# A change to a kernel

A Trainium2 kernel in raw Bass. Each change is traced through the code before it is run; then its result is given, and at the end why.

## The inputs

From the reference program:

~~~python
kernel_name = 'mk_lm_tower_d1_tok_ids256_r4_29ecfe'
~~~

The reference program's inputs, by name, type and shape:

~~~text
x: int32 [32, 128]
fside_BS_outcomes: float32 [32, 128]
fside_BS_timestamps: float32 [32, 128]
L0_tok_h_q: float32 [25000, 64]
L0_tok_W_o: float32 [1]
L0_tok_W_dt: float32 [1]
L0_tok_W_proj_w: float32 [64, 66]
L0_tok_W_proj_b: float32 [64]
L0_tok_ln_g: float32 [64]
L0_tok_ln_b: float32 [64]
L0_attn_Wks: float32 [8, 64, 32]
L0_attn_Wqs: float32 [8, 64, 32]
L0_attn_Wvs: float32 [8, 64, 64]
L0_attn_Wo: float32 [8, 64, 64]
L0_ffn_W_gat: float32 [64, 16]
L0_ffn_att_src: float32 [4, 4]
L0_ffn_att_dst: float32 [4, 4]
L0_ffn_b_gat: float32 [16]
L0_ffn_ln_gamma: float32 [16]
L0_ffn_ln_beta: float32 [16]
L0_ffn_W1: float32 [4, 64, 128]
L0_ffn_b1: float32 [4, 128]
L0_ffn_W2: float32 [4, 128, 64]
L0_ffn_b2: float32 [4, 64]
L0_ffn_edge_index: int32 [2, 262144]
~~~

## The kernel

This version passes the check below. Parts that the changes do not touch are left out, as marked.

~~~python
from contextlib import ExitStack
import concourse.bass as bass
from concourse import mybir
P = 128
N_TOK, D, N_Q = 4096, 64, 25000
NT = N_TOK // P
TG = 4
NG = NT // TG
GW = TG * P
H, K = 8, 32
FEATS = D + 3
NE_EXP, HEADS, HID = 4, 4, 128
N_EDGES = 262144
EC = N_EDGES // P
CW = 256
SW = 132
PITCH = 2 * P * SW
GROUPS = 4
GC = SW // GROUPS
OH = 64
N_CHUNK = EC // CW
LOCAL_BITS = 11
BLOCK_BITS = 7
KEPT = EC // 2
CHUNK_BITS = 8
ALL_BITS = CHUNK_BITS + 7
CL_BASE = float(1 << 24)
BAD = float(1 << 25)
LAST = float(N_TOK - 1)
ROW = HEADS + HEADS * NE_EXP
NS = HEADS * (1 + NE_EXP)
SROW = HEADS + NS
LOW = -1e30
LN_EPS = 1e-5
ATT_EPS = 1e-9
OOB = 1e6
N_VAR = 3 * NG + 1
ACT_TURN = GROUPS + 3
EXPERTS_FIRST, EXPERTS_COUNTING, EXPERTS_SCANNING = 6, 5, 3
HIST_TURNS = 3
FIRST_PULLED = 24
TURNS = 2 * (ALL_BITS - CHUNK_BITS)
TURN_AT = {23: (1,), 24: (3,), 25: (4,), 26: (5,), 27: (6,), 28: (8,), 29: (9,), 30: (10,), 31: (11, 12, 13)}
TURN_AT_GROUP = {6: 2, 7: 7}
COUNTS_GROUP = 5
RESULT_VEC, RESULT_POOL = ((0, 14), (14, 23)), (23, 32)
SORTED_BATCH = 21
CHUNK_AT = {21: (0,), 22: (1,), 24: (4,), 25: (5,), 26: (6,), 28: (9,), 29: (10, 11), 30: (12,)}
CHUNK_AT_GROUP = {6: (2,), 7: (7, 8)}
FIRST_FILLS, FILLS = (1, 2), (1, 2, 2, 2, 4, 4, 0, 0)
VEC_HIST = 5
VEC_SORT = 92
VEC_TURN = 70
F32 = mybir.dt.float32
BF16 = mybir.dt.bfloat16
I32 = mybir.dt.int32
ALU = mybir.AluOpType
ACT = mybir.ActivationFunctionType
X = mybir.AxisListType.X
C_ID, C_TRI, C_ONE, C_ID1, C_TRI1, C_SIGN = (P * n for n in range(6))
C_WIDTH = 5 * P + 8
B_G, B_B, B_SRC, B_DST, B_GAT, B_LG, B_LB, B_B2 = 0, 64, 128, 144, 160, 176, 192, 208
B_WO, B_WDT = 464, 465
B_WIDTH = 466
class Own:
    def __init__(self, eng, sem, before=0, turn=None, per_turn=0):
        self.eng, self.sem, self.n, self.before, self.turn, self.per_turn = eng, sem, 0, before, turn, per_turn
    def did(self, ins):
        ins.then_inc(self.sem, 1)
        self.n += 1
    def settle(self):
        at = self.before + self.n
        self.eng.wait_ge(self.sem, at if self.turn is None else self.turn * self.per_turn + at)
def every(turn, per_turn, n):
    return turn * per_turn + n
def build(nc, A, out):
    with ExitStack() as ctx:
        def sb(name, shape, dt=F32):
            return ctx.enter_context(nc.sbuf_tensor(name, shape, dt))
        def sem(name):
            return ctx.enter_context(nc.semaphore(name))
# ... lines 82 to 85 left out
        key_b = sb("key_b", [P, EC])
        h2 = sb("h2", [P, NT, D])
        tab = sb("tab", [P, NT, ROW])
        a_dst = sb("a_dst", [P, NT, HEADS])
# ... lines 90 to 102 left out
        def cut(shape, dt=F32, rows=P):
            n = 1
            for s in shape:
                n *= s
            words = n if dt != BF16 else n // 2
            v = arena[0:rows, used[0]:used[0] + words]
            used[0] += words
# ... lines 110 to 112 left out
            if len(shape) > 1:
                names = "abcd"[:len(shape)]
                v = v.rearrange(f"p ({' '.join(names)}) -> p {' '.join(names)}", **dict(zip(names, shape)))
            return v
        emb = cut([NT, D])
        cat_t = cut([N_TOK], rows=FEATS)
        h1 = cut([NT, D])
        exp_kq, relu_kq = cut([4, GW]), cut([4, GW])
        kq = cut([4, GW])
        vals = cut([2, H, D + 1])
        att = cut([2, 4, 2, P])
        w_tok = cut([D], rows=FEATS)
        w_kq = cut([4 * P], rows=D)
# ... lines 126 to 134 left out
        agg, agg2 = (cut([NT, HEADS * NE_EXP]) for _ in range(2))
        used[0] = 0
        oh_lo, oh_hi = cut([OH, CW], BF16), cut([OH, CW], BF16)
        after_hot = used[0]
        used[0] = 0
        seg = cut([SW, SROW])
        e_ad_at = used[0]
        e_ad, e_val, e_new, e_w, e_a = (cut([HEADS, SW]) for _ in range(5))
        ad_at = cut([SW, HEADS])
        assert used[0] <= after_hot
        used[0] = after_hot
        rows = cut([SW, ROW])
        assert used[0] <= ffn_at
        assert NT * SROW <= 2 * HEADS * SW
        carried = arena[:, e_ad_at:e_ad_at + NT * SROW].rearrange("p (t s) -> p t s", t=NT)
        clamped = rows.rearrange("p f r -> p (f r)")[:, 0:NT * SROW].rearrange("p (t s) -> p t s", t=NT)
        cen = sb("cen", [P, TG, D])
        sq = sb("sq", [P, TG, D])
        x2 = sb("x2", [P, TG, D])
        stat = sb("stat", [P, 4, TG])
        half = sb("half", [P, NT])
        feats = sb("feats", [NT, 2, P])
        q_idx = sb("q_idx", [P, NT], I32)
        q_f = sb("q_f", [P, NT])
        nv = sb("nv", [P, 2, 4, D])
        att_den = sb("att_den", [P, 2, H])
        prod = sb("prod", [P, TG, HEADS * NE_EXP])
        ck = [sb("ck0", [P, CW]), sb("ck1", [P, CW])]
        wk = sb("wk", [P, SW])
        ki = sb("ki", [P, CW], I32)
        ti = sb("ti", [P, CW], I32)
        si = sb("si", [P, CW], I32)
        tb, lb = sb("tb", [P, CW], BF16), sb("lb", [P, CW], BF16)
        dst_f = sb("dst_f", [P, SW])
        same = sb("same", [P, SW])
        mirror = sb("mirror", [P, CW])
        pen = sb("pen", [P, SW])
        hist = sb("hist", [P, NT])
        hist64 = sb("hist64", [OH, OH])
        clamped64 = sb("clamped64", [OH, OH])
        pos = sb("pos", [P, 4, NT])
        i_start, i_end = sb("i_start", [P, NT], I32), sb("i_end", [P, NT], I32)
        nonempty = sb("nonempty", [P, NT])
        i_first = sb("i_first", [P, 1], I32)
        ad_first = sb("ad_first", [P, HEADS])
        ends = sb("ends", [P, 4, NS])
        chain = sb("chain", [P, 9, P])
        carry = sb("carry", [P, SROW])
        i_carry = sb("i_carry", [P, 1], I32)
        new_m = sb("new_m", [P, NT, HEADS])
        fade = sb("fade", [P, 2, NT, HEADS])
        ps = ctx.enter_context(nc.psum_tensor("ps", [P, 8, 512], F32))
        d_tab = nc.dram_tensor("d_tab", [N_TOK, ROW], F32).ap()
        d_blocks = nc.dram_tensor("d_blocks", [P, EC], F32).ap()
        d_keys = nc.dram_tensor("d_keys", [N_CHUNK * PITCH], F32).ap()
        d_ad = nc.dram_tensor("d_ad", [P * SW, HEADS], F32).ap()
        d_adrow = nc.dram_tensor("d_adrow", [N_TOK, HEADS], F32).ap()
        d_carry = nc.dram_tensor("d_carry", [N_TOK, SROW], F32).ap()
        d_seg = nc.dram_tensor("d_seg", [P * SW, SROW], F32).ap()
        made = {}
        def S(name):
            if name not in made:
                made[name] = sem(name)
            return made[name]
        block = ctx.enter_context(nc.Block())
        tall = lambda ap, n: ap.unsqueeze(len(ap.shape)).to_broadcast(list(ap.shape) + [n])
        def sign(k):
            return const[:, C_SIGN + k - CHUNK_BITS + 1:C_SIGN + k - CHUNK_BITS + 2]
        def number(eng, which):
            eng.wait_ge(S("n_turns_set"), 4)
            return eng.value_load(n_turns[0:1, which:which + 1], min_val=1,
                                  max_val=(N_CHUNK, N_CHUNK, 2 * N_CHUNK, 2)[which])
        def further(eng, which, body, first=1):
            turns = number(eng, which)
            with eng.If(turns > first):
                with eng.Fori(first, turns) as i:
                    body(i)
        order = ["vo", ("turn", 0), ("token", 0)]
        for g in range(NG):
            order += [("x_t", g)] + [("kq", g, m) for m in range(4)]
            if g == COUNTS_GROUP:
                order += ["counts"]
            if g in TURN_AT_GROUP:
                order += [("chunk", TURN_AT_GROUP[g])]
            if g < NG - 1:
                order += [("turn", g + 1), ("token", g + 1)]
            for b in range(TG * g, TG * g + 2):
                order += [("values", b)] + [("chunk", m) for m in TURN_AT.get(b, ())]
            if g:
                order += [("x2_t", g - 1), ("nodes", g - 1)]
            for b in range(TG * g + 2, TG * g + TG):
# ... lines 226 to 230 left out
        def gated(TT, tiles, own):
            t = slice(*tiles)
            y4 = y_exp[:, t].rearrange("p t (e d) -> p t e d", e=NE_EXP)
            own.did(TT(y4, y4, tall(gate[:, 8:12, t].rearrange("p e t -> p t e"), D), ALU.mult))
            for x in range(NE_EXP):
                own.settle()
                ins = TT(h2[:, t], h2[:, t], y4[:, :, x, :], ALU.add)
                if x < NE_EXP - 1:
                    own.did(ins)
            return ins
        @block.sync
        def _(sp):
# ... lines 243 to 268 left out
            def wait(name, value):
                sp.wait_ge(S(name), value)
                sp.sem_inc(S("sync_passed"), 1)
            def store_chunk(i):
                wait("chunk_sorted", every(i, 1, 1))
                sp.dma_start(d_keys[bass.ds(i * PITCH, P * CW)].rearrange("(p f) -> p f", p=P), ck[1][:])\
                  .then_inc(S("keys_stored"), 16)
            def window(i, later):
                if later:
                    wait("window_read", every(i, 1, 0))
                sp.dma_start(wk[:], d_keys[bass.ds(i * (P * SW), P * SW)].rearrange("(p f) -> p f", p=P))\
                  .then_inc(S("window_in"), 16)
                if not later:
                    sp.wait_ge(S("tab_written"), 16)
                    sp.dma_start(last_row[:], d_tab[N_TOK - 1:N_TOK, :].to_broadcast([P, ROW])).then_inc(S("last_row_in"), 16)
# ... lines 284 to 302 left out
            window(0, False)
            further(sp, 2, lambda i: window(i, True))
            view = out.rearrange("b s d -> s b d")
            for n, (a, b) in enumerate(RESULT_VEC):
                sp.wait_ge(S("result"), n + 1)
                sp.dma_start(view[:, a:b], h2[:, a:b, :]).then_inc(S("stored"), 16)
            a, b = RESULT_POOL
            sp.wait_ge(S("result_pool"), 1)
            sp.dma_start(view[:, a:b], h2[:, a:b, :]).then_inc(S("stored"), 16)
            sp.wait_ge(S("stored"), 16 * (len(RESULT_VEC) + 1))
        @block.gpsimd
        def _(pool):
            pool.memset(half[:], -0.5).then_inc(S("half_set"), 1)
            pool.wait_ge(S("idx_ready"), 1)
            def embeddings(g):
                for t in range(TG * g, TG * g + TG):
                    pool.indirect_dma_start(out=emb[:, t, :], out_offset=None, in_=A["h_q"],
                                            in_offset=bass.IndirectOffsetOnAxis(q_idx[:, t:t + 1], 0))\
                        .then_inc(S(f"emb_in{g}"), 16)
            n_pow = 0
            def rsqrt():
                nonlocal n_pow
                n_pow += 1
                pool.wait_ge(S("var_ready"), n_pow)
                pool.tensor_tensor(stat[:, 2, :], stat[:, 1, :], half[:, 0:TG], ALU.pow).then_inc(S("rstd_ready"), 1)
            def mask(b):
                pool.wait_ge(S("att_ready"), b + 1)
                v = att[:, b % 2].rearrange("p j m s -> p (j m) s")
                pool.affine_select(out=v, in_=v, compare_op=ALU.is_ge, fill=0.0, base=0,
                                   pattern=[[0, H], [1, P]], channel_multiplier=-1).then_inc(S("masked"), 1)
# ... lines 333 to 353 left out
                def wait(name, value):
                    pool.wait_ge(S(name), value)
                    pool.sem_inc(S("pool_passed"), 1)
# ... lines 357 to 381 left out
                                            in_offset=bass.IndirectOffsetOnAxis(i_end[:, t:t + 1], 0))\
                        .then_inc(S(f"pulled_in{t // FIRST_PULLED}"), 16)
                wait("turn_done", every(i, 1, 1))
            window(0)
            further(pool, 2, window)
            pool.wait_ge(S("gates_ready"), 1)
            gated(pool.tensor_tensor, RESULT_POOL, Own(pool, S("pool_end"))).then_inc(S("result_pool"), 1)
        @block.scalar
        def _(act):
            act.wait_ge(S("abs_ready"), 1)
            act.activation(feats[:, 1, :], feats[:, 1, :], ACT.Ln, bias=1.0).then_inc(S("logged"), 1)
            done = 0
            def evacuate(item, *jobs):
                nonlocal done
                done += 1
                assert nth[item] == done, item
                act.wait_ge(S("bank_filled"), done)
                for out_, func, view in jobs:
                    last = act.activation(out_, view(ps[:, (done - 1) % 2, :]), func)
                last.then_inc(S("bank_read"), 1)
            whole = lambda v: v
            lower = lambda v: v[0:D, :]
            def token_part(g):
                evacuate(("turn", g), (cat_t[0:D, g * GW:(g + 1) * GW], ACT.Copy, lower))
                evacuate(("token", g), (h1[:, TG * g:TG * g + TG, :], ACT.Copy,
                                        lambda v: v[:, 0:TG * D].rearrange("p (t d) -> p t d", t=TG)))
            def node_part(g):
                evacuate(("x2_t", g), (x2_t[0:D, g * GW:(g + 1) * GW], ACT.Copy, lower))
                evacuate(("nodes", g), (tab[:, TG * g:TG * g + TG, HEADS:ROW], ACT.Copy,
                                        lambda v: v[:, 0:64].rearrange("p (t c) -> p t c", t=TG)))
            def turned(m):
                evacuate(("chunk", m), (mirror[:], ACT.Copy, lambda v: v[:, 0:CW]))
            evacuate("vo", (w_vo, ACT.Copy, lower))
            token_part(0)
            for g in range(NG):
                evacuate(("x_t", g), (x_t, ACT.Copy, lower))
                for m in range(4):
                    if g and m == 0:
                        act.wait_ge(S("kq_ready"), 4 * g)
                    evacuate(("kq", g, m), (relu_kq[:, m, :], ACT.Relu, whole), (exp_kq[:, m, :], ACT.Exp, whole))
                if g == COUNTS_GROUP:
                    evacuate("counts", (counts_row[:], ACT.Copy, lambda v: v[0:1, 0:3 * P]))
                if g in TURN_AT_GROUP:
                    turned(TURN_AT_GROUP[g])
                if g < NG - 1:
                    token_part(g + 1)
                for b in range(TG * g, TG * g + TG):
                    act.wait_ge(S("att_out"), b + 1)
                    if b >= 2:
                        act.wait_ge(S("av_out"), b - 1)
                    act.activation(att[:, b % 2], ps[:, 4:8, 0:2 * P].rearrange("p j (m s) -> p j m s", m=2),
                                   ACT.Copy).then_inc(S("att_ready"), 1)
                    if b == 0:
                        act.wait_ge(S("ones_set"), 1)
                    evacuate(("values", b), (vals[:, b % 2, :, 0:D], ACT.Copy, lambda v: v.rearrange("p (h e) -> p h e", h=H)))
                    for m in TURN_AT.get(b, ()):
                        turned(m)
                    if g and b == TG * g + 1:
                        node_part(g - 1)
            node_part(NG - 1)
            turned(14)
            def experts():
                for g in range(NG):
                    for x in range(NE_EXP):
                        if g and x == 0:
                            act.wait_ge(S("y_out"), 2 * g)
                        evacuate(("hidden", g, x), (hid[:, x, :], ACT.Gelu, whole))
                        if x % 2:
                            yield
                    for n in range(2 * g, 2 * g + 2):
                        act.wait_ge(S("y_out"), n + 1)
                        act.activation(y_exp[:, 2 * n:2 * n + 2, :], ps[:, 4 + n % 2, :].rearrange("p (t c) -> p t c", t=2),
                                       ACT.Copy).then_inc(S("y_read"), 1)
                        yield
            expert_work = experts()
            def window(i, first=False):
                for q in range(GROUPS):
                    if first and q:
                        for _ in range(EXPERTS_SCANNING if q < GROUPS - 1 else 4 * NG):
                            next(expert_work, None)
                    act.wait_ge(S("shift_ready"), every(i, GROUPS, q + 1))
                    c = slice(q * GC, (q + 1) * GC)
                    act.activation(e_a[:, :, c], e_a[:, :, c], ACT.Exp)
                    act.activation(e_w[:, :, c], e_w[:, :, c], ACT.Exp).then_inc(S("act_scan"), 1)
                act.wait_ge(S("chain_shift"), every(i, 1, 1))
                act.activation(chain[0:NS, 4:6, :], chain[0:NS, 4:6, :], ACT.Exp).then_inc(S("act_scan"), 1)
                if first:
                    act.wait_ge(S("fade_shift"), 1)
                    act.activation(fade[:], fade[:], ACT.Exp).then_inc(S("faded"), 1)
                for n in range(2):
                    act.wait_ge(S("fade_shift"), every(i, 2, 2 + n))
                    act.activation(fade[:], fade[:], ACT.Exp).then_inc(S("act_scan"), 1)
            for _ in range(EXPERTS_FIRST + HIST_TURNS * EXPERTS_COUNTING):
                next(expert_work)
            window(0, True)
            further(act, 2, window)
            act.wait_ge(S("var_ready"), N_VAR)
            act.activation(gate[:, 2, :], gate[:, 1, :], ACT.Sqrt).then_inc(S("root_ready"), 1)
            act.wait_ge(S("soft_shift"), 1)
            act.activation(gate[:, 8:12, :], gate[:, 8:12, :], ACT.Exp).then_inc(S("soft_exp"), 1)
        @block.tensor
        def _(pe):
# ... lines 484 to 486 left out
            def bank(item):
                nonlocal done
                done += 1
                assert nth[item] == done, item
                if done > 2:
                    pe.wait_ge(S("bank_read"), done - 2)
                return ps[:, (done - 1) % 2, :]
            def copied(item):
                pe.wait_ge(S("bank_read"), nth[item])
            to = bank("vo")
            for h in range(H):
                last = pe.matmul(to[0:D, h * D:(h + 1) * D], w_vt[:, h * D:(h + 1) * D], w_o[:, h * D:(h + 1) * D],
                                 start=True, stop=True)
            last.then_inc(S("bank_filled"), 1)
            def turn(item, tile_of):
                to = bank(item)
                for k in range(TG):
                    last = pe.transpose(to[0:D, k * P:(k + 1) * P], tile_of(k), ident)
                last.then_inc(S("bank_filled"), 1)
            def token_part(g, between=None):
                pe.wait_ge(S(f"emb_in{g}"), 16 * TG)
                turn(("turn", g), lambda k: emb[:, TG * g + k, :])
                if between is not None:
                    weigh(between)
                if g == 0:
                    pe.wait_ge(S("cat_rows"), 32)
                copied(("turn", g))
                to = bank(("token", g))
                for k in range(TG):
                    t = TG * g + k
                    last = pe.matmul(to[:, k * D:(k + 1) * D], cat_t[:, t * P:(t + 1) * P], w_tok, start=True, stop=True)
                last.then_inc(S("bank_filled"), 1)
            def node_part(g, between=None):
                pe.wait_ge(S("x2_ready"), g + 1)
                turn(("x2_t", g), lambda k: x2[:, k, :])
                if between is not None:
                    weigh(between)
                copied(("x2_t", g))
                to = bank(("nodes", g))
                for k in range(TG):
                    t = TG * g + k
                    last = pe.matmul(to[:, 16 * k:16 * k + 16], x2_t[0:D, t * P:(t + 1) * P], w_gat[:], start=True, stop=True)
                last.then_inc(S("bank_filled"), 1)
            def weigh(b):
                pe.wait_ge(S("masked"), b + 1)
                copied(("values", b))
                if b:
                    pe.wait_ge(S("av_read"), b)
                for h in range(H):
                    j, m = h % 4, h // 4
                    last = pe.matmul(ps[:, 2 + m, j * (D + 1):(j + 1) * (D + 1)], att[:, b % 2, j, m, :],
                                     vals[:, b % 2, h, :], start=True, stop=True)
                last.then_inc(S("av_out"), 1)
            def chunk_turn(m):
                n = (m + 1) // 2
                pe.wait_ge(S("to_columns" if m % 2 else "to_rows"), n)
                to = bank(("chunk", m))
                source = 0 if m % 2 else n % 2
                for q in range(2):
                    last = pe.transpose(to[:, q * P:(q + 1) * P], ck[source][:, q * P:(q + 1) * P], ident)
                last.then_inc(S("bank_filled"), 1)
            def chunk_turns(i):
                for n in range(1, ALL_BITS - CHUNK_BITS + 1):
                    for ready, done_, bank_, source in (("to_columns", "in_columns", 6, 0), ("to_rows", "in_rows", 7, n % 2)):
                        pe.wait_ge(S(ready), every(i, 7, n))
                        for q in range(2):
                            last = pe.transpose(ps[:, bank_, q * P:(q + 1) * P], ck[source][:, q * P:(q + 1) * P], ident)
                        last.then_inc(S(done_), 1)
            def features_turn(g):
                pe.wait_ge(S("xa_ready"), g + 1)
                turn(("x_t", g), lambda k: h2[:, TG * g + k, :])
            token_part(0)
            features_turn(0)
            for g in range(NG):
                copied(("x_t", g))
                for m in range(4):
                    pe.matmul(bank(("kq", g, m)), w_kq[:, m * P:(m + 1) * P], x_t, start=True, stop=True)\
                      .then_inc(S("bank_filled"), 1)
                if g == COUNTS_GROUP:
# ... lines 566 to 573 left out
                if g < NG - 1:
                    token_part(g + 1, TG * g - 1 if g else None)
                else:
                    weigh(TG * g - 1)
                pe.wait_ge(S("kq_ready"), 4 * (g + 1))
                for b in range(TG * g, TG * g + TG):
# ... lines 580 to 582 left out
                    for m in range(2):
                        for j in range(4):
                            last = pe.matmul(ps[:, 4 + j, m * P:(m + 1) * P], kq[32 * j:32 * j + 32, m, k * P:(k + 1) * P],
                                             kq[32 * j:32 * j + 32, 2 + m, k * P:(k + 1) * P], start=True, stop=True)
                    last.then_inc(S("att_out"), 1)
                    pe.matmul(bank(("values", b)), x_t[:, k * P:(k + 1) * P], w_vo, start=True, stop=True)\
                      .then_inc(S("bank_filled"), 1)
                    if b in TURN_AT:
                        chunk_turn(TURN_AT[b][0])
                    if g and k == 1:
                        node_part(g - 1, b - 1)
                        continue
                    if k == TG - 1 and g < NG - 1:
                        features_turn(g + 1)
                    if k:
# ... lines 598 to 600 left out
            chunk_turn(13)
            node_part(NG - 1)
            chunk_turn(14)
            def count(ready, columns, done_, value):
                pe.wait_ge(S(ready), value)
                for f in range(columns):
                    last = pe.matmul(ps[0:OH, 2, 0:OH], oh_lo[:, :, f], oh_hi[:, :, f], start=f == 0, stop=f == columns - 1)
                last.then_inc(S(done_), 1)
            def spread(source, c, low, high):
                v = source[:].rearrange("p (t b) -> p b t", b=2)
                pe.matmul(ps[:, 3, c:c + NT], low, v[:, 0, :], start=True, stop=False)
                return pe.matmul(ps[:, 3, c:c + NT], high, v[:, 1, :], start=False, stop=True)
            def experts():
                pe.wait_ge(S("x2_ones"), 1)
                for g in range(NG):
                    for x in range(NE_EXP):
                        pe.matmul(bank(("hidden", g, x)), w_hid[:, x * HID:(x + 1) * HID], x2_t[:, g * GW:(g + 1) * GW],
                                  start=True, stop=True).then_inc(S("bank_filled"), 1)
                        if x % 2:
                            yield
                    copied(("hidden", g, NE_EXP - 1))
                    for q in range(2):
                        n = 2 * g + q
                        if n >= 2:
                            pe.wait_ge(S("y_read"), n - 1)
                        for k in range(2):
                            for x in range(NE_EXP):
                                last = pe.matmul(ps[:, 4 + n % 2, k * 256 + x * D:k * 256 + (x + 1) * D],
                                                 hid[:, x, (2 * q + k) * P:(2 * q + k + 1) * P],
                                                 w_outp[:, x * D:(x + 1) * D], start=True, stop=True)
                        last.then_inc(S("y_out"), 1)
                        yield
            def window(i, between=None):
                count("onehots2", SW, "counted2", every(i, 1, 1))
                pe.wait_ge(S("hist_ready"), every(i, 1, 1))
                lows = slice(0, OH)
                spread(hist64, 0, ident[lows, :], ident1[lows, :])
                spread(hist64, 64, tri[lows, :], tri1[lows, :])
                spread(hist64, 96, ones[lows, :], ones[lows, :]).then_inc(S("cum_out"), 1)
                if between:
                    between()
                pe.wait_ge(S("ends_ready"), every(i, 1, 1))
                for q in range(4):
                    last = pe.transpose(ps[0:NS, 6, q * P:(q + 1) * P], ends[:, q, :], ident)
                last.then_inc(S("ends_turned"), 1)
                pe.wait_ge(S("chain_ready"), every(i, 1, 1))
                for q, row in enumerate((0, 1, 8)):
                    last = pe.transpose(ps[:, 7, q * P:(q + 1) * P], chain[:, row, :], ident)
                last.then_inc(S("carry_out"), 1)
            def between():
                for i in range(HIST_TURNS):
                    for _ in range(EXPERTS_COUNTING):
                        next(expert_work)
                    count("onehots", CW, "counted", i + 1)
                further(pe, 0, lambda i: count("onehots", CW, "counted", every(i, 1, 1)), HIST_TURNS)
                pe.wait_ge(S("clamped_ready"), 1)
                spread(clamped64, 128, ident[0:OH, :], ident1[0:OH, :]).then_inc(S("clamped_out"), 1)
                for _ in expert_work:
                    pass
            pe.wait_ge(S("att_ready"), NT)
            expert_work = experts()
            further(pe, 1, chunk_turns)
            for _ in range(EXPERTS_FIRST):
                next(expert_work)
            window(0, between)
            further(pe, 2, window)
        @block.vector
        def _(dve):
            own = Own(dve, S("vec_step"))
            def then(ins):
                own.did(ins)
                own.settle()
            TT, TS, STT = dve.tensor_tensor, dve.tensor_scalar, dve.scalar_tensor_tensor
            dve.wait_ge(S("idx_in"), 16)
            then(dve.tensor_copy(q_f[:], q_idx[:]))
            then(TS(q_f[:], q_f[:], 0.0, float(N_Q - 1), ALU.max, ALU.min))
            dve.tensor_copy(q_idx[:], q_f[:]).then_inc(S("idx_ready"), 1)
            then(dve.memset(cat_t[D:FEATS, :], 1.0))
            dve.memset(counts[:], 0.0)
            dve.wait_ge(S("feats_in"), 32)
            STT(feats[:, 1, :], feats[:, 1, :], -1.0, feats[:, 1, :], ALU.mult, ALU.max).then_inc(S("abs_ready"), 1)
            dve.wait_ge(S("par_in"), 16)
            then(TS(feats[:, 0, :], feats[:, 0, :], par[0:NT, B_WO:B_WO + 1], -5.0, ALU.mult, ALU.max))
            TS(feats[:, 0, :], feats[:, 0, :], 5.0, None, ALU.min).then_inc(S("feats_done"), 1)
            dve.wait_ge(S("logged"), 1)
            then(TS(feats[:, 1, :], feats[:, 1, :], par[0:NT, B_WDT:B_WDT + 1], -5.0, ALU.mult, ALU.max))
            TS(feats[:, 1, :], feats[:, 1, :], 5.0, None, ALU.min).then_inc(S("feats_done"), 1)
            dve.memset(vals[:, :, :, D:D + 1], 1.0).then_inc(S("ones_set"), 1)
            def edge_keys():
                own = Own(dve, S("key_step"))
                def then(ins):
                    own.did(ins)
                    own.settle()
# ... lines 694 to 721 left out
            def step(source, target, w, mirrored, steps):
                d = w // 2
                hi = source[:, :, w - 1:d - 1:-1] if mirrored and d > 1 else source[:, :, d:w]
                if steps.n:
                    steps.settle()
                TT(target[:, :, 0:d], source[:, :, 0:d], hi, ALU.min)
                steps.did(TT(target[:, :, d:w], source[:, :, 0:d], hi, ALU.max))
            def merges(levels, width, start, steps):
                src, dst = (key_a, key_b) if start is key_a else (key_b, key_a)
                for k in levels:
                    for j in range(k - 1, -1, -1):
                        w = 2 << j
                        blocks = [v[:, 0:width].rearrange("p (b w) -> p b w", w=w) for v in (src, dst)]
                        step(*blocks, w, j == k - 1, steps)
                        src, dst = dst, src
                        yield
                assert src is key_a
                steps.settle()
            def local_sort():
# ... lines 741 to 753 left out
                for j in range(BLOCK_BITS - 2, -1, -1):
# ... lines 755 to 757 left out
                    yield
                assert src is key_b
                yield from merges(range(BLOCK_BITS + 1, LOCAL_BITS), KEPT, key_b, steps)
            making, sorting_steps = edge_keys(), local_sort()
            def fill(n):
                for _ in range(n):
                    if next(making, True) is True:
                        next(sorting_steps, None)
            n_var = 0
            def normalise(x, o, last=None):
                nonlocal n_var
                then(dve.tensor_reduce(stat[:, 0, :], x, X, ALU.add))
                then(TS(stat[:, 0, :], stat[:, 0, :], -1.0 / D, None, ALU.mult))
                then(TT(cen[:], x, tall(stat[:, 0, :], D), ALU.add))
                then(TT(sq[:], cen[:], cen[:], ALU.mult))
                then(dve.tensor_reduce(stat[:, 3, :], sq[:], X, ALU.add))
                TS(stat[:, 1, :], stat[:, 3, :], 1.0 / D, LN_EPS, ALU.mult, ALU.add).then_inc(S("var_ready"), 1)
                n_var += 1
                if n_var > 2:
                    fill(1)
                dve.wait_ge(S("rstd_ready"), n_var)
                ins = TT(o, cen[:], tall(stat[:, 2, :], D), ALU.mult)
                if last:
                    ins.then_inc(S(last), 1)
                else:
                    then(ins)
            def across(c, n, mid):
                return par[:, c:c + n].unsqueeze(1).to_broadcast([P, mid, n])
            def token_part(g):
                dve.wait_ge(S("bank_read"), nth[("token", g)])
                t = slice(TG * g, TG * g + TG)
                normalise(h1[:, t, :], sq[:])
                then(TT(sq[:], sq[:], across(B_G, D, TG), ALU.mult))
                own.did(TT(h1[:, t, :], sq[:], across(B_B, D, TG), ALU.add))
                own.settle()
                normalise(h1[:, t, :], h2[:, t, :], "xa_ready")
            def features(g):
                for m in range(4):
                    dve.wait_ge(S("bank_read"), nth[("kq", g, m)])
                    STT(kq[:, m, :], exp_kq[:, m, :], 1.0, relu_kq[:, m, :], ALU.min, ALU.add).then_inc(S("kq_ready"), 1)
            def attended(b):
                dve.wait_ge(S("av_out"), b + 1)
                av = ps[:, 2:4, 0:4 * (D + 1)].rearrange("p m (j e) -> p m j e", j=4)
                d0, d1 = (att_den[:, q, :].rearrange("p (m j) -> p m j", m=2) for q in range(2))
                then(TS(d0, av[:, :, :, D], ATT_EPS, None, ALU.add))
                then(dve.reciprocal(d1, d0))
                dve.tensor_tensor(nv[:], av[:, :, :, 0:D], tall(d1, D), ALU.mult).then_inc(S("av_read"), 1)
                dve.wait_ge(S("av_read"), b + 1)
                then(dve.tensor_reduce(h2[:, b, :], nv[:].rearrange("p m j e -> p e (m j)"), X, ALU.add))
                own.did(TT(h2[:, b, :], h2[:, b, :], h1[:, b, :], ALU.add))
            def second_norm(g):
                own.settle()
                normalise(h2[:, TG * g:TG * g + TG, :], x2[:], "x2_ready")
            def node_part(g):
                t = slice(TG * g, TG * g + TG)
                dve.wait_ge(S("bank_read"), nth[("nodes", g)])
                for c, o in ((B_SRC, tab[:, t, 0:HEADS]), (B_DST, a_dst[:, t, :])):
                    then(TT(prod[:], tab[:, t, HEADS:ROW], across(c, 16, TG), ALU.mult))
                    ins = dve.tensor_reduce(o, prod[:].rearrange("p t (h e) -> p t h e", e=NE_EXP), X, ALU.add)
                    if c == B_DST:
                        ins.then_inc(S("tab_ready"), 1)
                    else:
                        then(ins)
            def chunk_sort(i, later):
                own = Own(dve, S("vec_sort"), -TURNS, i, VEC_SORT) if later else Own(dve, S("vec_sort"))
                def then(ins):
                    own.did(ins)
                    own.settle()
                if later:
                    dve.wait_ge(S("keys_stored"), every(i, 16, 0))
                keys = key_a[:, bass.ds(i * CW, CW)] if later else key_a[:, 0:CW]
                then(TS(ck[1][:], keys, CL_BASE, None, ALU.min))
                then(TS(mirror[:], ck[1][:, ::-1], const[:, C_SIGN + 1:C_SIGN + 2], None, ALU.mult))
# ... lines 831 to 833 left out
                def turned(m):
                    if later:
                        dve.wait_ge(S("in_columns" if m % 2 else "in_rows"), every(i - 1, 7, (m + 1) // 2))
                        then(dve.tensor_copy(mirror[:], ps[:, 7 - m % 2, 0:CW]))
                    else:
                        dve.wait_ge(S("bank_read"), nth[("chunk", m)])
                def steps_of(bits, target, last):
                    source = mirror[:]
                    for j in range(bits - 1, -1, -1):
# ... lines 843 to 845 left out
                        ins = TT(o[:, :, d:2 * d], a[:, :, 0:d], a[:, :, d:2 * d], ALU.max)
                        if j == 0 and last:
                            ins.then_inc(S(last), 1)
                        else:
                            then(ins)
                        source, target = ck[target][:], 1 - target
                    return 1 - target
                for k in range(CHUNK_BITS + 1, ALL_BITS + 1):
                    n = k - CHUNK_BITS
# ... lines 855 to 857 left out
                    turned(2 * n)
                    done_ = "chunk_sorted" if k == ALL_BITS else None
                    assert steps_of(CHUNK_BITS, 0, done_) == 1
                    if k < ALL_BITS:
                        TS(ck[0][:], ck[1][:], sign(k), None, ALU.mult).then_inc(S("to_columns"), 1)
                    yield
                assert own.n == (VEC_SORT if later else VEC_SORT - TURNS), own.n
            def later_chunk(i):
                for _ in chunk_sort(i, True):
                    pass
            chunk_steps = chunk_sort(0, False)
            def chunk(*numbers):
                for m in numbers:
                    next(chunk_steps)
# ... lines 872 to 897 left out
            for g in range(NG):
# ... lines 899 to 910 left out
                for k in range(TG - 1):
# ... lines 912 to 914 left out
                    elif b == SORTED_BATCH:
                        fill(LOCAL_BITS * LOCAL_BITS)
                        set_turns()
                    if g and k == 1:
                        node_part(g - 1)
                    attended(b)
                    chunk(*CHUNK_AT.get(b, ()))
# ... lines 922 to 925 left out
            chunk(13)
            node_part(NG - 1)
            chunk(14)
            further(dve, 1, later_chunk)
            def node_of(ints, columns, low, high):
                c = slice(0, columns)
                then(TS(ti[:, c], ints[:, c], low, OH - 1, ALU.logical_shift_right, ALU.bitwise_and))
                then(dve.tensor_copy(lb[:, c], ti[:, c]))
                then(TS(ti[:, c], ints[:, c], high, None, ALU.arith_shift_right))
                then(dve.tensor_copy(tb[:, c], ti[:, c]))
            def one_hots(columns, ready):
                for bits, hot in ((lb, oh_lo), (tb, oh_hi)):
                    for j in range(OH):
                        last = TS(hot[:, j, 0:columns], bits[:, 0:columns], float(j), None, ALU.is_equal)
                last.then_inc(S(ready), 1)
            def leaky(o):
                then(STT(o, o, 0.2, o, ALU.mult, ALU.max))
            def masked(part, present, tiles):
                m, s_ = part[:, :, 0:HEADS], part[:, :, HEADS:SROW]
                then(TT(m, m, tall(present, HEADS), ALU.mult))
                then(TS(pos[:, 3, tiles], present, -LOW, LOW, ALU.mult, ALU.add))
                then(TT(m, m, tall(pos[:, 3, tiles], HEADS), ALU.add))
                then(TT(s_, s_, tall(present, NS), ALU.mult))
            s5 = lambda v: v.rearrange("p t (h c) -> p t h c", h=HEADS)
            def merge(part, sent, value):
                m, s_ = part[:, :, 0:HEADS], s5(part[:, :, HEADS:SROW])
                then(TT(new_m[:], acc_m[:], m, ALU.max))
                TT(fade[:, 0], acc_m[:], new_m[:], ALU.subtract)
                TT(fade[:, 1], m, new_m[:], ALU.subtract).then_inc(S("fade_shift"), 1)
                dve.wait_ge(S(sent), value)
                then(dve.tensor_copy(acc_m[:], new_m[:]))
                then(TT(acc_s[:], acc_s[:], tall(fade[:, 0], 1 + NE_EXP), ALU.mult))
                then(TT(s_, s_, tall(fade[:, 1], 1 + NE_EXP), ALU.mult))
                then(TT(acc_s[:], acc_s[:], s_, ALU.add))
            def clamped_counts():
                nonlocal own
                before = own
                def turn(i, later):
                    nonlocal own
                    own = Own(dve, S("vec_hist"), 0, i, VEC_HIST) if later else Own(dve, S("vec_hist"), i * VEC_HIST)
                    keys = key_a[:, bass.ds(i * CW, CW)] if later else key_a[:, i * CW:(i + 1) * CW]
                    then(TS(ki[:], keys, CL_BASE, 2.0 * N_TOK, ALU.subtract, ALU.min))
                    node_of(ki, CW, 1, 7)
                    one_hots(CW, "onehots")
                    dve.wait_ge(S("counted"), every(i, 1, 1))
                    TT(clamped64[:], clamped64[:], ps[0:OH, 2, 0:OH], ALU.add).then_inc(S("clamped_added"), 1)
                    dve.wait_ge(S("clamped_added"), every(i, 1, 1))
                    assert own.n == VEC_HIST, own.n
                for i in range(HIST_TURNS):
                    turn(i, False)
                further(dve, 0, lambda i: turn(i, True), HIST_TURNS)
                own = Own(dve, S("vec_start"))
                dve.tensor_copy(ti[0:OH, 0:OH], clamped64[:]).then_inc(S("clamped_ready"), 1)
                then(dve.memset(chain[:], 0.0))
                dve.wait_ge(S("clamped_out"), 1)
                then(dve.tensor_copy(n_clamped[:], ps[:, 3, P:P + NT]))
                own = before
            def clamped_part():
# ... lines 984 to 996 left out
                then(dve.tensor_copy(p5[:, :, :, 1:], s5(lr(HEADS, ROW))))
                then(TT(clamped[:, :, HEADS:SROW], clamped[:, :, HEADS:SROW], tall(n_clamped[:], NS), ALU.mult))
                then(TS(hist[:], n_clamped[:], 0.0, None, ALU.is_gt))
                masked(clamped, hist[:], slice(0, NT))
# ... lines 1001 to 1004 left out
            def window(i, later):
                nonlocal own
                own = Own(dve, S("vec_turn"), 0, i, VEC_TURN) if later else Own(dve, S("vec_turn"))
                acted = lambda n: dve.wait_ge(S("act_scan"), every(i, ACT_TURN, n))
                dve.wait_ge(S("window_in"), every(i, 16, 16))
# ... lines 1010 to 1021 left out
                dve.wait_ge(S("counted2"), every(i, 1, 1))
                dve.tensor_copy(hist64[:], ps[0:OH, 2, 0:OH]).then_inc(S("hist_ready"), 1)
                dve.wait_ge(S("cum_out"), every(i, 1, 1))
                then(TS(nonempty[:], ps[:, 3, 0:NT], 0.0, None, ALU.is_gt))
                then(dve.tensor_copy(hist[:], ps[:, 3, 0:NT]))
                then(dve.tensor_copy(pos[:, 0, :], ps[:, 3, 96:96 + NT]))
# ... lines 1028 to 1110 left out
                then(dve.tensor_copy(carry[:, HEADS:SROW], ps[:, 7, P:P + NS]))
                dve.tensor_copy(i_carry[:], ps[:, 7, 2 * P:2 * P + 1]).then_inc(S("carry_ready"), 1)
                if not later:
                    clamped_part()
# ... lines 1115 to 1172 left out
def kernel(**inputs):
# ... lines 1174 to 1196 left out
    arrays = {
# ... lines 1198 to 1213 left out
        "no_carry": np.tile(np.array([LOW] * HEADS + [0.0] * NS, np.float32), NT)[None, :],
# ... lines 1215 to 1218 left out
    A = {k: nc.dram_tensor("in_" + k, a.shape, mybir.dt.from_np(a.dtype), kind="ExternalInput").ap()
         for k, a in arrays.items()}
    out = nc.dram_tensor("out", (NT, P, D), F32, kind="ExternalOutput").ap()
# ... lines 1222 to 1225 left out
~~~

## The check

Each version is built for the chip and then run in the instruction-level simulator with its race detector on. The run must end, and the outputs must be finite and agree with the reference within bounds. A version can fail by a data race, a semaphore race, a deadlock, NaN or inf, wrong values, a read of memory that it has not written, or a refusal by the build. The simulator fills memory that was never written with NaN and refuses most reads of bytes that still belong to an earlier tile. The race detector takes semaphore waits and drains, with what follows from them, as order. Queue order serves between TensorE's matmuls and transposes, except in the row-tile case below; on another engine it does not order a compute instruction's write after an earlier compute instruction's read, whatever the distance. It also counts as data races, when nothing orders them, two engines on one PSUM bank and 32-partition quadrant, reads included; two matmuls from different row tiles of one tiling mode into one bank and quadrant; and two Pool instructions in which different Q7 cores both read or both write the same 16 partitions, the cores being counted from each operand's start partition. A wait on an engine's compute instruction covers its earlier compute instructions. Most reads of SBUF or PSUM bytes last written under another tensor's name are refused, padding included.

## Change 1, to the kernel above

~~~diff
--- before.py
+++ after.py
@@ -156,7 +156,6 @@
         feats = sb("feats", [NT, 2, P])
         q_idx = sb("q_idx", [P, NT], I32)
         q_f = sb("q_f", [P, NT])
-        nv = sb("nv", [P, 2, 4, D])
         att_den = sb("att_den", [P, 2, H])
         prod = sb("prod", [P, TG, HEADS * NE_EXP])
         ck = [sb("ck0", [P, CW]), sb("ck1", [P, CW])]
@@ -179,6 +178,8 @@
         ad_first = sb("ad_first", [P, HEADS])
         ends = sb("ends", [P, 4, NS])
         chain = sb("chain", [P, 9, P])
+        avs = chain.rearrange("p a b -> p (a b)")[:, 0:2 * H * (D + 1)]\
+                   .rearrange("p (b m j e) -> p b m j e", b=2, m=2, j=4)
         carry = sb("carry", [P, SROW])
         i_carry = sb("i_carry", [P, 1], I32)
         new_m = sb("new_m", [P, NT, HEADS])
@@ -403,12 +404,22 @@
             lower = lambda v: v[0:D, :]
             def token_part(g):
                 evacuate(("turn", g), (cat_t[0:D, g * GW:(g + 1) * GW], ACT.Copy, lower))
+                if g > 1:
+                    weighed(TG * (g - 1) - 1)
                 evacuate(("token", g), (h1[:, TG * g:TG * g + TG, :], ACT.Copy,
                                         lambda v: v[:, 0:TG * D].rearrange("p (t d) -> p t d", t=TG)))
-            def node_part(g):
+            def node_part(g, between=None):
                 evacuate(("x2_t", g), (x2_t[0:D, g * GW:(g + 1) * GW], ACT.Copy, lower))
+                if between is not None:
+                    weighed(between)
                 evacuate(("nodes", g), (tab[:, TG * g:TG * g + TG, HEADS:ROW], ACT.Copy,
                                         lambda v: v[:, 0:64].rearrange("p (t c) -> p t c", t=TG)))
+            def weighed(b):
+                act.wait_ge(S("av_out"), b + 1)
+                if b >= 2:
+                    act.wait_ge(S("av_used"), b - 1)
+                act.activation(avs[:, b % 2], ps[:, 2:4, 0:4 * (D + 1)].rearrange("p m (j e) -> p m j e", j=4), ACT.Copy)\
+                   .then_inc(S("av_read"), 1)
             def turned(m):
                 evacuate(("chunk", m), (mirror[:], ACT.Copy, lambda v: v[:, 0:CW]))
             evacuate("vo", (w_vo, ACT.Copy, lower))
@@ -425,6 +436,8 @@
                     turned(TURN_AT_GROUP[g])
                 if g < NG - 1:
                     token_part(g + 1)
+                else:
+                    weighed(TG * g - 1)
                 for b in range(TG * g, TG * g + TG):
                     act.wait_ge(S("att_out"), b + 1)
                     if b >= 2:
@@ -435,9 +448,15 @@
                         act.wait_ge(S("ones_set"), 1)
                     evacuate(("values", b), (vals[:, b % 2, :, 0:D], ACT.Copy, lambda v: v.rearrange("p (h e) -> p h e", h=H)))
                     for m in TURN_AT.get(b, ()):
+                        if m == 13:
+                            weighed(NT - 1)
                         turned(m)
+                        if m == 11:
+                            weighed(b - 1)
                     if g and b == TG * g + 1:
-                        node_part(g - 1)
+                        node_part(g - 1, b - 1)
+                    elif b > TG * g and b < NT - 1:
+                        weighed(b - 1)
             node_part(NG - 1)
             turned(14)
             def experts():
@@ -796,14 +815,16 @@
                     dve.wait_ge(S("bank_read"), nth[("kq", g, m)])
                     STT(kq[:, m, :], exp_kq[:, m, :], 1.0, relu_kq[:, m, :], ALU.min, ALU.add).then_inc(S("kq_ready"), 1)
             def attended(b):
-                dve.wait_ge(S("av_out"), b + 1)
-                av = ps[:, 2:4, 0:4 * (D + 1)].rearrange("p m (j e) -> p m j e", j=4)
+                dve.wait_ge(S("av_read"), b + 1)
+                av = avs[:, b % 2]
+                nv = av[:, :, :, 0:D]
                 d0, d1 = (att_den[:, q, :].rearrange("p (m j) -> p m j", m=2) for q in range(2))
                 then(TS(d0, av[:, :, :, D], ATT_EPS, None, ALU.add))
                 then(dve.reciprocal(d1, d0))
-                dve.tensor_tensor(nv[:], av[:, :, :, 0:D], tall(d1, D), ALU.mult).then_inc(S("av_read"), 1)
-                dve.wait_ge(S("av_read"), b + 1)
-                then(dve.tensor_reduce(h2[:, b, :], nv[:].rearrange("p m j e -> p e (m j)"), X, ALU.add))
+                then(TT(nv, nv, tall(d1, D), ALU.mult))
+                dve.tensor_reduce(h2[:, b, :], nv.rearrange("p m j e -> p e m j"), mybir.AxisListType.XY, ALU.add)\
+                   .then_inc(S("av_used"), 1)
+                dve.wait_ge(S("av_used"), b + 1)
                 own.did(TT(h2[:, b, :], h2[:, b, :], h1[:, b, :], ALU.add))
             def second_norm(g):
                 own.settle()
~~~

### Trace

1. Hunks in order.
   - `nv` (SBUF, [P,2,4,64]) is removed.
   - `avs` is a view of `chain`: 2·8·65 = 1040 of its 1152 words, shaped [P,2,2,4,65].
   - ACT `token_part` gains `weighed(TG*(g-1)-1)` for g > 1, between the turn and token evacuations.
   - ACT `node_part` gains `between`. New `weighed(b)` waits `av_out`, waits `av_used`, copies PSUM banks 2 and 3 to `avs[:, b % 2]`, and increments `av_read`.
   - The g = 7 `else` gains `weighed(27)`.
   - The batch loop gains `weighed` calls, with special cases at m == 11 and m == 13.
   - DVE `attended` waits `av_read`, works in `avs`, multiplies in place, reduces over XY, and increments and waits `av_used`.

2. Does `weighed` run once per b, in order?
   - g=0: `token_part(0)` and `token_part(1)` give none; b=1,2,3 take the `elif` and give 0,1,2.
   - g=1: `token_part(2)` gives 4·1−1 = 3; b=4 none; b=5 goes through `node_part(0, 4)`; b=6,7 give 5,6.
   - g=4: `token_part(5)` gives 15; b=17 gives 16; then 17, 18.
   - g=7: the `else` gives 27; b=29 gives 28; b=30 gives 29. At b=31, `b < NT - 1` is false, and TURN_AT[31] = (11,12,13) gives `turned(11)`, 30, `turned(12)`, 31, `turned(13)`.

   This is 32 calls in order, so `av_read` reaches b+1 exactly after batch b. `nth` is unaffected, because `weighed` does not touch `done`.

3. Does ACT's new queue order fit PE's?
   - PE `token_part(g + 1, TG * g - 1 if g else None)` does the turn, `weigh(4g-1)`, then `copied(turn)` and the token matmuls. ACT does turn, `weighed(4g-1)`, token.
   - PE `node_part(g - 1, b - 1)` does x2_t, `weigh(b-1)`, nodes. ACT matches.
   - At k=3, PE issues `features_turn(g+1)` before the batch's weigh. ACT weighs, then evacuates x_t in the next g. PE does not wait for that evacuation before weighing; `copied(("x_t", g))` comes at the top of the next g. The x_t bank needs only `bank_read` of two items back, already evacuated by ACT.
   - PE lines 598 to 600, holding the ordinary weigh and part of b=31's tail, are left out. The printed `chunk_turn(13)` after the loop fits weigh(31) before chunk 13, but where weigh(31) and chunk 12 sit is not seen.

4. Can the waits form a cycle? PE `weigh(b)` needs `av_read` ≥ b, which is ACT `weighed(b-1)`. That waits only on PE's earlier `weigh(b-1)` and on `av_used` ≥ b−2, meaning `attended(b-3)`. ACT items ahead of `weighed(b)` (att b+1, values b+1, turned items) are filled by PE ahead of `weigh(b)`. ACT's `av_out` wait before att b+1 asks for value b, which is weigh(b−1). That wait lies behind ACT's new `weighed(b-1)`, which already asks for the same value.

5. Do DVE's chunk steps close a cycle through `turned`?
   - b=23: ACT does `turned(1)` then `weighed(22)`. DVE does `attended(22)` then `chunk(1)`. PE's chunk 1 needs `chunk(0)`, done after attended(21), whose copy is at ACT b=22.
   - b=30: PE chunk 10 needs DVE `chunk(9)`, which follows attended(28). `weighed(28)` is in b=29's `node_part`, behind `turned(9)`, which needs `chunk(8)` from the start of g=7.
   - b=31: DVE runs attended(29), `chunk(10, 11)`, attended(30), `chunk(12)`, attended(31), `chunk(13)`. `chunk(11)` needs `turned(11)`, which precedes `weighed(30)`. Chunk 12 needs `to_rows` from `chunk(11)`, and `turned(12)` needs no attended(30). `weighed(31)` needs `av_used` 30, which is attended(29). `turned(13)` needs `chunk(12)`.

   Each wait points backwards. DVE lines 872 to 914 and 922 to 925 are partly left out, including where chunk 3 and attended(4g+3) sit. ACT's `weighed` needs only attended two batches back, which likely leaves slack for either placement.

6. Does `token_part` on DVE stall because ACT now puts `weighed(4g-1)` ahead of the token evacuation? At g=1, weighed(3) needs `av_used` 2, which is attended(1), run in DVE's g=0 loop. At g=6, weighed(23) needs attended(21), run in g=5. No attended of the current group is needed.

7. PSUM banks 2 and 3. PE writes `ps[:, 2 + m, ...]` after `pe.wait_ge(S("av_read"), b)`, and `av_read` is now incremented by the ACT copy itself. ACT reads after `av_out` b+1. DVE no longer reads those banks in `attended`. The later `count` writes bank 2 after `onehots` or `onehots2`, from DVE past `av_read` 32. The Trainium skill's PSUM page makes two engines on one bank and quadrant an error, reads included; these semaphores keep them apart.

8. `avs` slots.
   - ACT `weighed(b)` overwrites slot b%2 after `av_used` ≥ b−1, which is the reduce of attended(b−2). For b=2 that is 1; for b=31 it is 30. Slots 0 and 1 first hold b=0 and 1 without a wait, and no earlier reader is printed.
   - Inside `attended`, TS, reciprocal and the in-place TT each settle through `then`. The reduce reads after the TT settles, and its `av_used` wait precedes the add on `h2`.
   - `att_den` reuse is safe because the reciprocal and TT that read it were settled.

9. Does `chain` collide with its own use? `then(dve.memset(chain[:], 0.0))` in `clamped_counts` follows attended(31) on DVE, which waited `av_read` 32 and `av_used` 32, covering both ACT's writes and DVE's reads. Every printed ACT, PE or later use of `chain` hangs on semaphores after that. The view carries `chain`'s own name, so no byte changes tensor. Words 1040 to 1151 are not read before the memset covers them.

10. Orders that used to come from DVE's direct `av_out` wait: `h2[:, b]` being overwritten after PE's `features_turn` read it, and `kq` being overwritten by the next `features`. ACT waits `av_out` b+1 before incrementing `av_read`, so DVE's `av_read` wait carries the same PE history.

11. Shapes and engines.
    - The ACT copy takes fp32 PSUM [P,2,4,65] with steps 512, 65, 1, spans two banks and writes SBUF. ACT may read PSUM, and the att copy already spans four banks.
    - TT has two SBUF inputs, both starting at partition 0.
    - The reduce input is [P,64,2,4] with steps 1, 260, 65; XY folds m and j, and the output is [P,64] in `h2`. Only e 0 to 63 enters, so the denominator column stays out.
    - `own` still gains four increments per call: TS, reciprocal, TT, add.
    - `chain.rearrange` is called on the tensor itself, where other lines write `[:]` first. Whether the handle takes it is not shown. Any other use of `nv` would lie in left-out lines.

12. Values: the arithmetic is the same division and an eight-term sum, in fp32, with at most another summation order.

13. Weighing: no race, cycle or unread write was found. The riskiest new access is ACT's write of `avs[:, b % 2]`, closed by `act.wait_ge(S("av_used"), b - 1)`. The riskiest order is at b=31, closed by placing 30 and 31 around `turned(12)`. What remains is the unseen PE tail and the handle's `rearrange`. The forecast is a pass.

Verdict before the run: it passes the check (chance of passing: 86 in 100).

### Result

The version passed the check. It also gave the right result on a Trainium2 chip.

## Why change 1 passed

A near version failed with a data race:

~~~text
PsumBankConflict: PSUM bank conflict (core 0): PE WRITE(ps) and the earlier Activation READ(ps) both use PSUM bank 4, partitions 0-31, and nothing orders them: the earlier instruction is Activation instruction #20 and engine PE is only synchronized with Activation instructions through #19.
Prior Instruction I-1764 : ACT Activation wait:S[av_out]>=1 out=[dt.float32@arena_set+15376:[[28672, 128], [1, 1024]]] in=[dt.float32@ps_set+2048:[[4096, 128], [512, 4], [1, 256]], 0, 1, 0] func=ActivationFunctionType.Copy  update:S[att_ready]++1
[cut]
~~~

From that version to this one (the hunks that bear on the fault; 7 others are left out):

~~~diff
--- before.py
+++ after.py
@@ -199,8 +200,4 @@
         block = ctx.enter_context(nc.Block())
         tall = lambda ap, n: ap.unsqueeze(len(ap.shape)).to_broadcast(list(ap.shape) + [n])
-        def weighed(b):
-            if b % 2:
-                return ps[:, 4:8, 2 * P:2 * P + 2 * (D + 1)].rearrange("p j (m e) -> p m j e", m=2)
-            return ps[:, 2:4, 0:4 * (D + 1)].rearrange("p m (j e) -> p m j e", j=4)
         def sign(k):
             return const[:, C_SIGN + k - CHUNK_BITS + 1:C_SIGN + k - CHUNK_BITS + 2]
@@ -535,10 +550,10 @@
                 pe.wait_ge(S("masked"), b + 1)
                 copied(("values", b))
-                if b >= 2:
-                    pe.wait_ge(S("av_read"), b - 1)
+                if b:
+                    pe.wait_ge(S("av_read"), b)
                 for h in range(H):
                     j, m = h % 4, h // 4
-                    last = pe.matmul(weighed(b)[:, m, j, :], att[:, b % 2, j, m, :], vals[:, b % 2, h, :],
-                                     start=True, stop=True)
+                    last = pe.matmul(ps[:, 2 + m, j * (D + 1):(j + 1) * (D + 1)], att[:, b % 2, j, m, :],
+                                     vals[:, b % 2, h, :], start=True, stop=True)
                 last.then_inc(S("av_out"), 1)
             def chunk_turn(m):
~~~

The easiest place to break is which PSUM bank PE's `weigh` writes while ACT copies scores.

In the near version `weighed(b)` returned `ps[:, 4:8, ...]` for odd b, the banks that ACT's `att` copy reads. Counting the printed ACT activations from 1 (Ln, vo, turn 0, token 0, x_t, eight for kq, turn 1, token 1, then att and values for b=0 and 1) makes #19 the values-1 copy and #20 the att-2 copy. The message fits: `wait:S[av_out]>=1` and input at ps+2048, which is bank 4. The PE write is likely `weigh(1)`, whose waits `masked` 2 and `copied(("values", b))` reach only #19. Disjoint columns do not help; the PSUM page, the check and the message all go by bank and quadrant.

Here `weigh` writes only `ps[:, 2 + m, ...]`, banks 2 and 3, away from the score banks. Overlap with the new reader is stopped by `pe.wait_ge(S("av_read"), b)`, since ACT's own copy makes that increment. The copies go to two `avs` slots, each held by `act.wait_ge(S("av_used"), b - 1)`, so DVE works on SBUF. The near version was not run on a chip; this version gave the right result there.

The trace in hindsight. The forecast was right. Step 7 decided it: banks 2 and 3, with `av_read` coming from ACT's copy; step 8 closes the slots. Step 2 recounts to 32 calls, b=0 to 31, in order, and step 11 to four `own` increments per call and strides 1, 260, 65.



Step 7 did not set the `weigh` banks against the score banks 4 to 7, where the near version failed. Steps 3, 5 and 6 leaned on left-out lines: the ordinary PE weigh, the place of weigh(31), and parts of DVE's batch loop. The pass settles those placements as consistent, and the doubts of step 11: `chain.rearrange` on the handle is accepted, and no remaining use of `nv` stopped the build.

To carry over. When matmul output buffers or their reader are moved in PSUM, check each writer's waits against every other engine's read of the same bank and quadrant, disjoint columns included, by counting which instruction of that engine the waits actually cover.
